# A change to a kernel

A Trainium2 kernel in raw Bass. Each change is traced through the code before it is run; then its result is given, and at the end why.

## The inputs

From the reference program:

~~~python
kernel_name = 'mk_xattn_ffn_d1_seqx_r8_6b2e9e'
~~~

The reference program's inputs, by name, type and shape:

~~~text
x: float32 [32, 128, 128]
ctx_1024: float32 [32, 128, 128]
L0_xattn_Wq: float32 [128, 128]
L0_xattn_bq: float32 [128]
L0_xattn_Wk: float32 [128, 128]
L0_xattn_bk: float32 [128]
L0_xattn_Wv: float32 [128, 128]
L0_xattn_bv: float32 [128]
L0_xattn_Wo: float32 [128, 128]
L0_xattn_bo: float32 [128]
L0_ffn_wqkv: float32 [2, 128, 1536]
L0_ffn_q_scale: float32 [2, 64]
L0_ffn_k_scale: float32 [2, 64]
L0_ffn_wo: float32 [2, 512, 128]
L0_ffn_ln_g: float32 [2, 128]
L0_ffn_ln_b: float32 [2, 128]
L0_ffn_w1: float32 [2, 128, 682]
L0_ffn_b1: float32 [2, 682]
L0_ffn_w2: float32 [2, 341, 128]
L0_ffn_b2: float32 [2, 128]
~~~

## The kernel

This version passes the check below. Parts that the changes do not touch are left out, as marked.

~~~python
from contextlib import ExitStack
import concourse.bass as bass
from concourse import mybir
fp32 = mybir.dt.float32
bf16 = mybir.dt.bfloat16
ALU = mybir.AluOpType
ACT = mybir.ActivationFunctionType
AX = mybir.AxisListType
LEAD = 4
class Signal:
    def __init__(self, sem, per):
        self.sem, self.per = sem, per
def after(signal, g, k=None):
    return (g + LEAD) * signal.per + (signal.per if k is None else k)
# ... lines 15 to 23 left out
def build(nc, ins, out):
    x, ctx_in = ins["x"], ins["ctx_1024"]
    NS, T, D = x.shape
    HX, DX = 16, 8
    HL, DL = 8, 64
    LAYERS = ins["L0_ffn_wqkv"].shape[0]
    INNER = HL * DL
    HID = ins["L0_ffn_w2"].shape[1]
    NJ = (HID + 127) // 128
    REST = HID - 128 * (NJ - 1)
    CH = 4
# ... lines 35 to 40 stand in the diff
    with ExitStack() as ctx:
        def sb(name, shape, dt=fp32):
            return ctx.enter_context(nc.sbuf_tensor(name, shape, dt))
        def signal(name, per=1):
            return Signal(ctx.enter_context(nc.semaphore(name)), per)
        x_all = sb("x_all", [128, NS, D])
        y_all = sb("y_all", [128, NS, D])
        ident = sb("ident", [128, 128])
        identb = sb("identb", [128, 128], bf16)
        shiftm = sb("shiftm", [128, 128])
        bandm = sb("bandm", [128, CH * 128], bf16)
        ropex = sb("ropex", [128, 2, DX])
# ... lines 53 to 59 stand in the diff
        biasx = sb("biasx", [128, 3 * D])
        box = sb("box", [128, D])
        wqkv = sb("wqkv", [128, 3 * INNER])
        wol = sb("wol", [128, INNER // 128, D])
        w1 = sb("w1", [128, 2 * HID])
        w2 = sb("w2", [128, NJ, D])
        b1 = sb("b1", [128, 2, NJ])
        lgb = sb("lgb", [128, 2])
        ctxb = sb("ctxb", [128, 2, D])
# ... lines 69 to 76 left out
        xn = sb("xn", [128, 2, D])
        hT = sb("hT", [128, 2, 2, 128])
        raw = sb("raw", [128, 2, 2, INNER])
        sq = sb("sq", [128, 2 * INNER])
        ss = sb("ss", [128, 2, 2 * HL])
        ssc = sb("ssc", [128, 2 * HL])
        rn = sb("rn", [128, 2, 2 * HL])
        t1 = sb("t1", [128, 2, 2, INNER])
# ... lines 85 to 95 stand in the diff
        oT = sb("oT", [128, INNER])
        yb = sb("yb", [128, 2, D])
        gate = sb("gate", [128, 2, NJ, 128])
        hid = sb("hid", [128, 2, NJ, 128])
        ps = ctx.enter_context(nc.psum_tensor("ps", [128, 8, 512], fp32))
        S = lambda n: ctx.enter_context(nc.semaphore(n))
        shift_zero, const_in, wx_loaded, setup_v, setup_t, setup_e = S("shift_zero"), S("const_in"), S("wx_loaded"), S("setup_v"), S("setup_t"), S("setup_e")
        x_in = [S("x_in0"), S("x_in1")]
        ctx_in_sem = [S("ctx_in0"), S("ctx_in1")]
        wl_in, wf_in, tab_ready, out_add, out_done = S("wl_in"), S("wf_in"), S("tab_ready"), S("out_add"), S("out_done")
        settled = S("settled")
        x_stat, x_mv, x_ve, x_rstd, x_norm = (signal(n) for n in ("x_stat", "x_mv", "x_ve", "x_rstd", "x_norm"))
# ... lines 108 to 116 stand in the diff
        l_yb, l_ht, l_htc = signal("l_yb"), signal("l_ht"), signal("l_htc", 2)
        l_qk, l_vp = signal("l_qk"), signal("l_vp")
        l_raw, l_sq, l_v, l_ss, l_ssc, l_rn = (signal(n) for n in ("l_raw", "l_sq", "l_v", "l_ss", "l_ssc", "l_rn"))
        l_t2, l_t1, l_add, l_rot = signal("l_t2", 2), signal("l_t1"), signal("l_add"), signal("l_rot")
        l_qkt, l_qktc = signal("l_qkt"), signal("l_qktc")
        l_s, l_max, l_sub, l_exp, l_pt, l_ptc, l_pv, l_rsum, l_o = (
            signal(n, HL // CH) for n in ("l_s", "l_max", "l_sub", "l_exp", "l_pt", "l_ptc", "l_pv", "l_rsum", "l_o"))
        l_ot, l_otc, l_wo = signal("l_ot"), signal("l_otc"), signal("l_wo")
        y_attn = signal("y_attn")
        f_yb, f_sh, f_stat, f_mv, f_ve, f_rstd = (signal(n) for n in ("f_yb", "f_sh", "f_stat", "f_mv", "f_ve", "f_rstd"))
        f_norm, f_t, f_tc, f_w1 = signal("f_norm", 2), signal("f_t"), signal("f_tc"), signal("f_w1", 2)
        f_gate, f_hid, f_w2 = signal("f_gate", NJ), signal("f_hid", NJ), signal("f_w2")
        def begin(eng, *signals):
            for s in signals:
                eng.sem_inc(s.sem, LEAD * s.per)
        def rows(j):
            return 128 if j < NJ - 1 else REST
        def bc(ap, shape):
            return ap.to_broadcast(shape)
        def settle(eng):
            eng.sem_inc(settled, 1)
# ... lines 138 to 147 stand in the diff
                eng.dma_start(wx_in[:, i, :], ins["L0_xattn_" + name]).then_inc(wx_loaded, 16)
            for dst, src in consts:
                eng.dma_start(dst, src).then_inc(const_in, 16)
            for i, name in enumerate(("bq", "bk", "bv")):
                eng.dma_start(biasx[:, i * D:(i + 1) * D],
                              ins["L0_xattn_" + name].partition_broadcast(128)).then_inc(const_in, 16)
            eng.dma_start(box[:, :], ins["L0_xattn_bo"].partition_broadcast(128)).then_inc(const_in, 16)
# ... lines 155 to 216 left out
                eng.dma_start(out[c * n:(c + 1) * n, :, :].rearrange("s t d -> t s d"),
                              x_all[:, c * n:(c + 1) * n, :]).then_inc(out_done, 16)
# ... lines 219 to 225 stand in the diff
            for i in range(4):
# ... lines 227 to 283 stand in the diff
                    mm.then_inc(x_pv.sem, 1)
                def o_T():
                    g = t - X_WEIGH
                    eng.wait_ge(x_o.sem, after(x_o, g))
                    eng.transpose(ps[:, 7, 256:384], o_sb[:, 0:128], ident[:, :]).then_inc(x_ot.sem, 1)
                def project_out():
                    g = t - X_WEIGH
                    eng.wait_ge(x_otc.sem, after(x_otc, g))
# ... lines 292 to 326 stand in the diff
            with eng.Fori(0, LAYERS) as layer:
                base = layer * NS
                def step_l(t, p, active):
                    def tokens_T():
                        g, b = base + t - L_PROJ, (p - L_PROJ) % 2
                        eng.wait_ge(l_yb.sem, after(l_yb, g))
                        eng.wait_ge(l_htc.sem, after(l_htc, g - 1))
                        eng.transpose(ps[:, 0, 0:128], yb[:, b, :], ident[:, :]).then_inc(l_ht.sem, 1)
                    def project_qk():
                        g, b = base + t - L_PROJ, (p - L_PROJ) % 2
                        eng.wait_ge(l_htc.sem, after(l_htc, g))
                        eng.wait_ge(l_sq.sem, after(l_sq, g - 1))
                        for c in range(2):
                            mm = eng.matmul(ps[:, 1 + c, :], hT[:, b, 0, :], wqkv[:, c * INNER:(c + 1) * INNER],
                                            start=True, stop=True)
                        mm.then_inc(l_qk.sem, 1)
# ... lines 343 to 348 left out
                    def qk_T():
                        g, b = base + t - L_SCORE, (p - L_SCORE) % 2
                        eng.wait_ge(l_rot.sem, after(l_rot, g))
                        eng.wait_ge(l_sub.sem, after(l_sub, g - 1))
                        for i in range(2 * INNER // 128):
                            mm = eng.transpose(ps[:, 4 + i // 4, (i % 4) * 128:(i % 4 + 1) * 128],
                                               rot[:, b, i * 128:(i + 1) * 128], ident[:, :])
                        mm.then_inc(l_qkt.sem, 1)
                    def scores():
# ... lines 358 to 361 left out
                        for h in range(HL):
# ... lines 363 to 365 left out
                            mm = eng.matmul(ps[:, 4 + c, s * 128:(s + 1) * 128], q, k,
# ... lines 367 to 369 left out
                    def prob_T(c):
                        g, b = base + t - L_WEIGH, (p - L_WEIGH) % 2
                        eng.wait_ge(l_exp.sem, after(l_exp, g, c + 1))
                        if c == 0:
                            eng.wait_ge(l_otc.sem, after(l_otc, g - 1))
                        else:
                            eng.wait_ge(y_attn.sem, after(y_attn, g - 1))
                        for h in range(c * CH, (c + 1) * CH):
                            mm = eng.transpose(ps[:, 6 + c, (h % CH) * 128:(h % CH + 1) * 128],
                                               prob[:, b, h, :], ident[:, :])
                        mm.then_inc(l_pt.sem, 1)
                    def weigh(c):
                        g, b = base + t - L_WEIGH, (p - L_WEIGH) % 2
                        eng.wait_ge(l_ptc.sem, after(l_ptc, g, c + 1))
                        if c == 0:
                            eng.wait_ge(l_v.sem, after(l_v, g))
                        for s in range(CH):
                            mm = eng.matmul(ps[:, 6 + c, s * (DL + 1):(s + 1) * (DL + 1)],
                                            probT[:, c * CH + s, :], vl[:, b, 2 * s + c, :], start=True, stop=True)
                        mm.then_inc(l_pv.sem, 1)
                    def o_T():
                        g = base + t - L_WEIGH
                        eng.wait_ge(l_o.sem, after(l_o, g))
                        for i in range(INNER // 128):
                            mm = eng.transpose(ps[:, 6, i * 128:(i + 1) * 128],
                                               o_sb[:, i * 128:(i + 1) * 128], ident[:, :])
                        mm.then_inc(l_ot.sem, 1)
                    def project_out():
# ... lines 398 to 400 left out
                        for i in range(NB):
                            mm = eng.matmul(ps[:, 7, 0:128], oT[:, i * 128:(i + 1) * 128], wol[:, i, :],
# ... lines 403 to 427 left out
                def step_f(t, p, active):
# ... lines 429 to 439 left out
                    def expand():
# ... lines 441 to 443 left out
                        for half, bank in ((1, 3 + 4 * b), (0, 2 + 4 * b)):
                            for j in range(NJ):
                                lo = half * HID + 128 * j
                                mm = eng.matmul(ps[0:rows(j), bank, j * 128:(j + 1) * 128],
                                                w1[:, lo:lo + rows(j)], hT[:, b, 0, :], start=True, stop=True)
                            mm.then_inc(f_w1.sem, 1)
                    def contract():
# ... lines 451 to 453 left out
                        for j in range(NJ):
                            k = rows(j) + (j == NJ - 1)
                            mm = eng.matmul(ps[:, 4, 0:128], hid[0:k, b, j, :], w2[0:k, j, :],
                                            start=(j == 0), stop=(j == NJ - 1))
                        mm.then_inc(f_w2.sem, 1)
# ... lines 459 to 465 left out
                        tokens_T()
                eng.wait_ge(wf_in, (layer + 1) * (16 * N_WF_IN))
# ... lines 468 to 474 stand in the diff
            def step_x(t, p, active):
                def tokens_T():
                    g, b = t - X_PROJ, (p - X_PROJ) % 2
# ... lines 478 to 528 stand in the diff
                def step_l(t, p, active):
                    def tokens_T():
# ... lines 531 to 533 left out
                        H = D // 2
                        eng.activation(hT[0:H, b, 0, :], ps[0:H, 0, 0:128], ACT.Copy).then_inc(l_htc.sem, 1)
                        eng.activation(hT[H:D, b, 0, 1:128], ps[H:D, 0, 0:127], ACT.Copy).then_inc(l_htc.sem, 1)
                    def prob_T(c):
                        g = base + t - L_WEIGH
                        eng.wait_ge(l_pt.sem, after(l_pt, g, c + 1))
                        eng.wait_ge(l_pv.sem, after(l_pv, g - 1, c + 1))
                        eng.activation(probT[:, c * CH:(c + 1) * CH, :].rearrange("p a b -> p (a b)"),
                                       ps[:, 6 + c, :], ACT.Copy).then_inc(l_ptc.sem, 1)
# ... lines 543 to 560 left out
                    def qk_T():
                        g, b = base + t - L_SCORE, (p - L_SCORE) % 2
                        eng.wait_ge(l_qkt.sem, after(l_qkt, g))
                        eng.wait_ge(l_s.sem, after(l_s, g - 2))
                        eng.activation(qkT[:, b, :], ps[:, 4:6, :].rearrange("p a b -> p (a b)"), ACT.Copy)\
                           .then_inc(l_qktc.sem, 1)
                    def exps(c):
                        g, b = base + t - L_SCORE, (p - L_SCORE) % 2
                        eng.wait_ge(l_sub.sem, after(l_sub, g, c + 1))
                        s = prob[:, b, c * CH:(c + 1) * CH, :].rearrange("p a b -> p (a b)")
                        eng.activation(s, s, ACT.Exp, scale=SCALE_L).then_inc(l_exp.sem, 1)
# ... lines 572 to 613 left out
                        tokens_T()
                eng.wait_ge(wf_in, (layer + 1) * (16 * N_WF_IN))
# ... lines 616 to 622 stand in the diff
            eng.memset(vx[:, :, :, :], 1.0).then_inc(setup_v, 1)
            eng.memset(vl[:, :, :, :], 1.0).then_inc(setup_v, 1)
            eng.memset(hid[:, :, :, :], 1.0).then_inc(setup_v, 1)
# ... lines 626 to 631 stand in the diff
            def step_x(t, p, active):
                def stats(k):
                    g, b = t - X_STAT, (p - X_STAT) % 2
                    if k == 0:
                        eng.wait_ge(x_in[b], 8 * (g - b + 2))
                        settle(eng)
                        eng.bn_stats(st[:, b, 0, :], x_all[:, bass.ds(t, 1), :]).then_inc(x_stat.sem, 1)
                    if k == 1:
                        eng.wait_ge(x_stat.sem, after(x_stat, g))
                        settle(eng)
                        eng.bn_aggr(mv[:, b, :], st[:, b, 0, :]).then_inc(x_mv.sem, 1)
                    if k == 2:
                        eng.wait_ge(x_mv.sem, after(x_mv, g))
                        eng.wait_ge(x_rstd.sem, after(x_rstd, g - 2))
                        eng.tensor_scalar(ve[:, b, :], mv[:, b, 1:2], EPS, None, ALU.add).then_inc(x_ve.sem, 1)
                def normalise():
                    g, b = t - X_PROJ, (p - X_PROJ) % 2
                    eng.wait_ge(x_rstd.sem, after(x_rstd, g))
                    eng.wait_ge(x_tr.sem, after(x_tr, g - 2))
                    eng.tensor_scalar(xn[:, b, :].unsqueeze(1), x_all[:, bass.ds(g, 1), :], mv[:, b, 0:1],
                                      rstd[:, b, :], ALU.subtract, ALU.mult).then_inc(x_norm.sem, 1)
                def bias_qk():
# ... lines 654 to 688 stand in the diff
                    o = ps[:, 7, 0:HX * (DX + 1)].rearrange("p (h d) -> p h d", d=DX + 1)
                    eng.reciprocal(rsum[:, :].unsqueeze(2), o[:, :, DX:DX + 1]).then_inc(x_rsum.sem, 1)
                def o_norm():
                    g = t - X_WEIGH
                    o = ps[:, 7, 0:HX * (DX + 1)].rearrange("p (h d) -> p h d", d=DX + 1)
                    eng.wait_ge(x_rsum.sem, after(x_rsum, g))
                    eng.wait_ge(x_ot.sem, after(x_ot, g - 1))
                    eng.tensor_tensor(o_sb[:, 0:128].rearrange("p (h d) -> p h d", d=DX), o[:, :, 0:DX],
                                      bc(rsum[:, :].unsqueeze(2), [128, HX, DX]), ALU.mult).then_inc(x_o.sem, 1)
# ... lines 698 to 717 left out
                def normalise_y():
                    g, b = t - X_Y, (p - X_Y) % 2
                    eng.wait_ge(x_rstd2.sem, after(x_rstd2, g))
                    eng.tensor_scalar(y_all[:, bass.ds(g, 1), :], x_all[:, bass.ds(g, 1), :],
                                      mv2[:, b, 0:1], rstd2[:, b, :], ALU.subtract, ALU.mult).then_inc(y_in.sem, 1)
                if active(X_PROJ):
# ... lines 724 to 727 left out
                    stats2(0)
                if active(X_STAT):
# ... lines 730 to 755 stand in the diff
                    bias_qk()
                if active(X_WEIGH):
                    o_norm()
                if active(X_ROT):
                    bias_v()
                if active(X_WEIGH):
                    residual()
            pipeline(eng, step_x, NS, X_Y)
            with eng.Fori(0, LAYERS) as layer:
# ... lines 765 to 771 left out
                def step_l(t, p, active):
# ... lines 773 to 802 left out
                    def maxima(c):
                        g, b = base + t - L_SCORE, (p - L_SCORE) % 2
                        eng.wait_ge(l_s.sem, after(l_s, g, c + 1))
                        eng.tensor_reduce(top[:, b, c * CH:(c + 1) * CH],
                                          ps[:, 4 + c, :].rearrange("p (h k) -> p h k", k=128), AX.X, ALU.max)\
                           .then_inc(l_max.sem, 1)
                    def subtract(c):
                        g, b = base + t - L_SCORE, (p - L_SCORE) % 2
                        eng.wait_ge(l_max.sem, after(l_max, g, c + 1))
                        eng.wait_ge(l_pt.sem, after(l_pt, g - 2, c + 1))
                        eng.tensor_tensor(prob[:, b, c * CH:(c + 1) * CH, :],
                                          ps[:, 4 + c, :].rearrange("p (h k) -> p h k", k=128),
                                          bc(top[:, b, c * CH:(c + 1) * CH].unsqueeze(2), [128, CH, 128]),
                                          ALU.subtract).then_inc(l_sub.sem, 1)
# ... lines 817 to 915 left out
            for c in range(4):
                part = x_all[:, c * n:(c + 1) * n, :]
# ... lines 918 to 924 stand in the diff
                def inv_std():
                    g, b = t - X_STAT, (p - X_STAT) % 2
                    eng.wait_ge(x_ve.sem, after(x_ve, g))
                    eng.wait_ge(x_norm.sem, after(x_norm, g - 2))
                    eng.tensor_tensor(rstd[:, b, :], ve[:, b, :], nhalf[:, 0:1], ALU.pow).then_inc(x_rstd.sem, 1)
                def rotary():
                    g, b = t - X_ROT, (p - X_ROT) % 2
                    eng.wait_ge(x_bias.sem, after(x_bias, g))
                    eng.wait_ge(x_rot.sem, after(x_rot, g - 2))
                    r = raw[:, 0, 0, 0:256].rearrange("p (h d) -> p h d", d=DX)
                    u = t1[:, b, 0, 0:256].rearrange("p (h d) -> p h d", d=DX)
                    w = t2[:, b, 0, 0:256].rearrange("p (h d) -> p h d", d=DX)
                    H2, NH = DX // 2, 2 * HX
                    eng.tensor_tensor(u, r, bc(ropex[:, 0:1, :], [128, NH, DX]), ALU.mult).then_inc(x_t.sem, 1)
                    eng.tensor_tensor(w[:, :, 0:H2], r[:, :, H2:DX], bc(ropex[:, 1:2, 0:H2], [128, NH, H2]),
# ... lines 940 to 951 stand in the diff
                    eng.wait_ge(x_norm.sem, after(x_norm, g))
                    eng.tensor_tensor(xi, xi, box[:, :].unsqueeze(1), ALU.add).then_inc(x_bo.sem, 1)
                def inv_std2():
                    g, b = t - X_Y, (p - X_Y) % 2
# ... lines 956 to 970 stand in the diff
                def step_l(t, p, active):
                    def copy_y():
# ... lines 973 to 975 left out
                        settle(eng)
                        eng.tensor_copy(yb[:, b:b + 1, :], y_all[:, bass.ds(t - L_PROJ, 1), :]).then_inc(l_yb.sem, 1)
                    def rotary():
                        g, b = base + t - L_ROT, (p - L_ROT) % 2
                        H2 = DL // 2
                        eng.wait_ge(l_raw.sem, after(l_raw, g))
                        eng.wait_ge(l_add.sem, after(l_add, g - 2))
                        r = raw[:, b, :, :].rearrange("p a (h d) -> p a h d", d=DL)
                        w = t2[:, b, :, :].rearrange("p a (h d) -> p a h d", d=DL)
                        for dst, src in ((slice(0, H2), slice(H2, DL)), (slice(H2, DL), slice(0, H2))):
                            eng.tensor_tensor(w[:, :, :, dst], r[:, :, :, src],
                                              bc(tab[:, 1:4:2, dst].unsqueeze(2), [128, 2, HL, H2]), ALU.mult)\
                               .then_inc(l_t2.sem, 1)
# ... lines 989 to 1023 left out
def constants(T, DX, HX, DL):
    import numpy as np
    f = np.float32
    ident = np.eye(128, dtype=f)
# ... lines 1028 to 1035 left out
    ropex = np.stack([np.cos(ang), np.sin(ang) * sign], axis=1)
    half = np.arange(0, DL, 2, dtype=f)
    inv = (f(1.0) / f(10000.0) ** (half / f(DL))).astype(f)
    ang = t[:, None] * inv[None, :]
    ang = np.concatenate([ang, ang], axis=-1).astype(f)
    base = (half + f(0.4 * DL)) / f(1.4 * DL)
    power = (t - f(T // 2)) / f(32.0)
    scale = (base[None, :] ** power[:, None]).astype(f)
    scale = np.concatenate([scale, scale], axis=-1)
# ... lines 1045 to 1053 stand in the diff
    from concourse.bass_utils import run_bass_kernel_spmd
    nc = bacc.Bacc("TRN2", target_bir_lowering=False, num_devices=1)
    arrays = {name: np.ascontiguousarray(inputs[name]) for name in _INS}
    arrays.update({k: np.ascontiguousarray(v) for k, v in constants(128, 8, 16, 64).items()})
    ins = {name: nc.dram_tensor(name + "_dram", a.shape, mybir.dt.from_np(a.dtype), kind="ExternalInput").ap()
           for name, a in arrays.items()}
    out = nc.dram_tensor("out_dram", inputs["x"].shape, fp32, kind="ExternalOutput").ap()
    build(nc, ins, out)
    r = run_bass_kernel_spmd(nc, [{name + "_dram": a for name, a in arrays.items()}], core_ids=[0])
    return r.results[0]["out_dram"]
~~~

## The check

Each version is built for the chip and then run in the instruction-level simulator with its race detector on. The run must end, and the outputs must be finite and agree with the reference within bounds. A version can fail by a data race, a semaphore race, a deadlock, NaN or inf, wrong values, a read of memory that it has not written, or a refusal by the build. The simulator fills memory that was never written with NaN and refuses most reads of bytes that still belong to an earlier tile. The race detector takes semaphore waits and drains, with what follows from them, as order. Queue order serves between TensorE's matmuls and transposes, except in the row-tile case below; on another engine it does not order a compute instruction's write after an earlier compute instruction's read, whatever the distance. It also counts as data races, when nothing orders them, two engines on one PSUM bank and 32-partition quadrant, reads included; two matmuls from different row tiles of one tiling mode into one bank and quadrant; and two Pool instructions in which different Q7 cores both read or both write the same 16 partitions, the cores being counted from each operand's start partition. A wait on an engine's compute instruction covers its earlier compute instructions. Most reads of SBUF or PSUM bytes last written under another tensor's name are refused, padding included.

## Change 1, to the kernel above

~~~diff
--- before.py
+++ after.py
@@ -35,6 +35,9 @@
     EPS = 1e-5
     SCALE_X = float(DX) ** -0.5
     SCALE_L = 8.0
+    NG, GW, SLOTS = HX // 2, 2 * DX, 6
+    KG = SLOTS * GW
+    HIGH, MID, LOW = (slice(0, 3), slice(2, 5)), (slice(3, 6, 2), slice(0, 6, 5)), (4, 1)
     X_STAT, X_PROJ, X_ROT, X_SCORE, X_WEIGH, X_Y = range(6)
     L_PROJ, L_ROT, L_SCORE, L_WEIGH = range(4)
     F_STAT, F_NORM, F_UP, F_DOWN = range(4)
@@ -53,7 +56,9 @@
         ropel = sb("ropel", [128, 4, DL])
         scales = sb("scales", [128, 4, DL])
         tab = sb("tab", [128, 4, DL])
-        hmask = sb("hmask", [128, HX])
+        gmask = sb("gmask", [128, 2])
+        selin = sb("selin", [3 * HX, HX])
+        sel = sb("sel", [3 * HX, HX, 128], bf16)
         nhalf = sb("nhalf", [128, 2 * HL])
         wx_in = sb("wx_in", [128, 4, D])
         wx = sb("wx", [128, 4, D])
@@ -85,11 +90,17 @@
         t2 = sb("t2", [128, 2, 2, INNER])
         rot = sb("rot", [128, 2, 2 * INNER])
         qkT = sb("qkT", [128, 2, 2 * INNER])
-        kx = sb("kx", [128, 2, HX, 128])
+        parts = sb("parts", [128, 2, 2, NG, SLOTS, GW], bf16)
+        rest = sb("rest", [128, 2 * D])
+        qx = sb("qx", [KG, 2, NG, 128], bf16)
+        kx = sb("kx", [KG, 2, NG, 2, 128], bf16)
+        topp = sb("topp", [128, 3, HX], bf16)
+        topr = sb("topr", [128, HX])
+        topT = sb("topT", [3 * HX, 128], bf16)
         vx = sb("vx", [128, 2, HX, DX + 1])
         vl = sb("vl", [128, 2, HL, DL + 1])
         top = sb("top", [128, 2, HX])
-        prob = sb("prob", [128, 2, HX, 128])
+        prob = sb("prob", [128, 2, HL, 128])
         probT = sb("probT", [128, HX, 128])
         rsum = sb("rsum", [128, HX])
         o_sb = sb("o_sb", [128, INNER])
@@ -108,9 +119,11 @@
         x_tr, x_trc, x_proj, x_vproj = (signal(n) for n in ("x_tr", "x_trc", "x_proj", "x_vproj"))
         x_bias, x_v = signal("x_bias"), signal("x_v")
         x_t, x_rot, x_bo = signal("x_t", 3), signal("x_rot"), signal("x_bo")
-        x_qkt, x_qc, x_kx = signal("x_qkt"), signal("x_qc"), signal("x_kx")
-        x_s, x_max, x_sub, x_exp = (signal(n, HX // CH) for n in ("x_s", "x_max", "x_sub", "x_exp"))
-        x_pt, x_ptc, x_pv = (signal(n, HX // CH) for n in ("x_pt", "x_ptc", "x_pv"))
+        x_hi, x_rest, x_mid, x_lo = signal("x_hi", 2), signal("x_rest"), signal("x_mid", 2), signal("x_lo", 2)
+        x_qkt, x_qkc = signal("x_qkt", 4), signal("x_qkc", 4)
+        x_s, x_max = signal("x_s", HX // CH), signal("x_max", HX // CH)
+        x_topp, x_topt, x_toptc = signal("x_topp", 4), signal("x_topt"), signal("x_toptc")
+        x_st, x_exp, x_pv = (signal(n, HX // CH) for n in ("x_st", "x_exp", "x_pv"))
         x_rsum, x_o, x_ot, x_otc, x_wo, x_res = (signal(n) for n in ("x_rsum", "x_o", "x_ot", "x_otc", "x_wo", "x_res"))
         x_stat2, x_mv2, x_ve2, x_rstd2 = (signal(n) for n in ("x_stat2", "x_mv2", "x_ve2", "x_rstd2"))
         y_in = signal("y_in")
@@ -138,10 +151,10 @@
         block = ctx.enter_context(nc.Block())
         consts = [(ident[:, :], ins["c_ident"]), (shiftm[:, :], ins["c_shift"]),
                   (sq[:, 0:128], ins["c_band"]), (ropex[:, :, :], ins["c_ropex"]), (ropel[:, :, :], ins["c_ropel"]),
-                  (hmask[:, :], ins["c_hmask"])]
+                  (gmask[:, :], ins["c_gmask"]), (selin[:, :], ins["c_sel"])]
         N_CONST = len(consts) + 4
         N_WL, N_WF_IN = 2 + 6, 4 + 2 * NJ + 2
-        N_SETUP = 7
+        N_SETUP = 8
         @block.sync
         def _(eng):
             for i, name in enumerate(("Wq", "Wk", "Wv", "Wo")):
@@ -219,7 +232,7 @@
             eng.wait_ge(out_done, 16 * OUT_CHUNKS)
         @block.tensor
         def _(eng):
-            begin(eng, x_tr, x_proj, x_vproj, x_qkt, x_s, x_pt, x_pv, x_ot, x_wo,
+            begin(eng, x_tr, x_proj, x_vproj, x_qkt, x_s, x_topt, x_st, x_pv, x_ot, x_wo,
                   l_ht, l_qk, l_vp, l_qkt, l_s, l_pt, l_pv, l_ot, l_wo, f_sh, f_t, f_w1, f_w2)
             eng.wait_ge(wx_loaded, 64)
             eng.wait_ge(const_in, 16 * N_CONST)
@@ -227,57 +240,69 @@
                 mm = eng.transpose(ps[:, 0, i * 128:(i + 1) * 128], wx_in[:, i, :], ident[:, :])
             mm.then_inc(setup_t, 1)
             eng.wait_ge(setup_e, 1)
+            eng.wait_ge(setup_v, N_SETUP)
             def step_x(t, p, active):
                 def project_in():
                     g, b = t - X_PROJ, (p - X_PROJ) % 2
                     eng.wait_ge(x_norm.sem, after(x_norm, g))
                     eng.wait_ge(ctx_in_sem[b], 8 * (g - b + 2))
                     eng.wait_ge(x_trc.sem, after(x_trc, g - 1))
-                    eng.transpose(ps[:, 0, 0:128], xn[:, b, :], ident[:, :])
-                    eng.transpose(ps[:, 0, 128:256], ctxb[:, b, :], ident[:, :]).then_inc(x_tr.sem, 1)
+                    eng.wait_ge(x_v.sem, after(x_v, g - 2))
+                    eng.wait_ge(x_bias.sem, after(x_bias, g - 1))
+                    eng.transpose(ps[:, 1, 0:128], xn[:, b, :], ident[:, :])
+                    eng.transpose(ps[:, 1, 128:256], ctxb[:, b, :], ident[:, :]).then_inc(x_tr.sem, 1)
                 def project_qk():
                     g, b = t - X_PROJ, (p - X_PROJ) % 2
                     eng.wait_ge(x_trc.sem, after(x_trc, g))
-                    eng.wait_ge(x_bias.sem, after(x_bias, g - 1))
-                    eng.wait_ge(x_v.sem, after(x_v, g - 2))
-                    eng.matmul(ps[:, 1, 0:128], hT[:, b, 0, :], wx[:, 0, :], start=True, stop=True)
-                    eng.matmul(ps[:, 1, 128:256], hT[:, b, 1, :], wx[:, 1, :], start=True, stop=True)\
+                    eng.matmul(ps[:, 1, 256:384], hT[:, b, 0, :], wx[:, 0, :], start=True, stop=True)
+                    eng.matmul(ps[:, 1, 384:512], hT[:, b, 1, :], wx[:, 1, :], start=True, stop=True)\
                        .then_inc(x_proj.sem, 1)
                 def project_v():
                     g, b = t - X_ROT, (p - X_ROT) % 2
                     eng.wait_ge(x_v.sem, after(x_v, g - 1))
                     eng.wait_ge(x_bias.sem, after(x_bias, g))
-                    eng.matmul(ps[:, 1, 256:384], hT[:, b, 1, :], wx[:, 2, :], start=True, stop=True)\
+                    if active(X_PROJ):
+                        eng.wait_ge(x_trc.sem, after(x_trc, g + 1))
+                    eng.matmul(ps[:, 1, 0:128], hT[:, b, 1, :], wx[:, 2, :], start=True, stop=True)\
                        .then_inc(x_vproj.sem, 1)
-                def qk_T():
-                    g, b = t - X_ROT, (p - X_ROT) % 2
-                    eng.wait_ge(x_rot.sem, after(x_rot, g))
-                    eng.wait_ge(x_qc.sem, after(x_qc, g - 1))
-                    eng.transpose(ps[:, 2, 0:128], rot[:, b, 0:128], ident[:, :])
-                    eng.transpose(ps[:, 2, 128:256], rot[:, b, 128:256], ident[:, :]).then_inc(x_qkt.sem, 1)
+                def parts_T(i):
+                    g, b = t - X_SCORE, (p - X_SCORE) % 2
+                    eng.wait_ge(x_lo.sem, after(x_lo, g))
+                    eng.wait_ge(x_qkc.sem, after(x_qkc, g - 1, i + 3))
+                    for n in range(4):
+                        mm = eng.matmul(ps[0:KG, 2 + i % 2, n * 128:(n + 1) * 128],
+                                        parts[:, b, i // 2, (i % 2) * 4 + n, :, :].rearrange("p s d -> p (s d)"),
+                                        identb[:, :], start=True, stop=True)
+                    mm.then_inc(x_qkt.sem, 1)
                 def scores(c):
                     g, b = t - X_SCORE, (p - X_SCORE) % 2
+                    eng.wait_ge(x_qkc.sem, after(x_qkc, g, 3 + c // 2))
+                    eng.wait_ge(x_max.sem, after(x_max, g - 1, c + 3))
+                    for n in range(2):
+                        mm = eng.matmul(ps[:, 4 + c % 2, n * 256:(n + 1) * 256], qx[:, b, 2 * c + n, :],
+                                        kx[:, b, 2 * c + n, :, :].rearrange("p a b -> p (a b)"), start=True, stop=True)
+                    mm.then_inc(x_s.sem, 1)
+                def maxima_T():
+                    g = t - X_WEIGH
+                    eng.wait_ge(x_topp.sem, after(x_topp, g))
+                    eng.wait_ge(x_res.sem, after(x_res, g - 1))
+                    eng.matmul(ps[0:3 * HX, 7, 256:384], topp[:, :, :].rearrange("p s h -> p (s h)"), identb[:, :],
+                               start=True, stop=True).then_inc(x_topt.sem, 1)
+                def scores_T(c):
+                    g, b = t - X_WEIGH, (p - X_WEIGH) % 2
                     if c == 0:
-                        eng.wait_ge(x_qc.sem, after(x_qc, g))
-                        eng.wait_ge(x_kx.sem, after(x_kx, g))
-                    eng.wait_ge(x_sub.sem, after(x_sub, g - 1, c + 3))
-                    eng.matmul(ps[:, 3 + c % 2, :], qkT[:, b, 0:128],
-                               kx[:, b, c * CH:(c + 1) * CH, :].rearrange("p a b -> p (a b)"),
-                               start=True, stop=True).then_inc(x_s.sem, 1)
-                def prob_T(c):
+                        eng.wait_ge(x_toptc.sem, after(x_toptc, g))
+                    eng.wait_ge(x_exp.sem, after(x_exp, g - 1, c + 3))
+                    for h in range(c * CH, (c + 1) * CH):
+                        dst = ps[:, 6 * (1 - c % 2), (h % CH) * 128:(h % CH + 1) * 128]
+                        eng.matmul(dst, sel[:, h, :], topT[:, :], start=True, stop=False)
+                        mm = eng.matmul(dst, kx[:, b, h // 2, h % 2, :], qx[:, b, h // 2, :], start=False, stop=True)
+                    mm.then_inc(x_st.sem, 1)
+                def weigh(c):
                     g, b = t - X_WEIGH, (p - X_WEIGH) % 2
                     eng.wait_ge(x_exp.sem, after(x_exp, g, c + 1))
-                    eng.wait_ge(x_ptc.sem, after(x_ptc, g - 1, c + 3))
-                    for h in range(CH):
-                        mm = eng.transpose(ps[:, 5 + c % 2, h * 128:(h + 1) * 128],
-                                           prob[:, b, c * CH + h, :], ident[:, :])
-                    mm.then_inc(x_pt.sem, 1)
-                def weigh(c):
-                    g, b = t - X_WEIGH, (p - X_WEIGH) % 2
-                    eng.wait_ge(x_ptc.sem, after(x_ptc, g, c + 1))
                     if c == 0:
                         eng.wait_ge(x_v.sem, after(x_v, g))
-                        eng.wait_ge(x_res.sem, after(x_res, g - 1))
                     for h in range(c * CH, (c + 1) * CH):
                         mm = eng.matmul(ps[:, 7, h * (DX + 1):(h + 1) * (DX + 1)], probT[:, h, :],
                                         vx[:, b, h, :], start=True, stop=True)
@@ -292,35 +317,42 @@
                     eng.matmul(ps[:, 7, 384:512], oT[:, 0:128], wx[:, 3, :], start=True, stop=True)\
                        .then_inc(x_wo.sem, 1)
                 if active(X_SCORE):
-                    scores(0)
-                if active(X_WEIGH):
-                    prob_T(0)
-                if active(X_SCORE):
-                    scores(1)
-                if active(X_WEIGH):
-                    prob_T(1)
+                    parts_T(0)
+                    parts_T(1)
                 if active(X_PROJ):
                     project_in()
                 if active(X_WEIGH):
+                    maxima_T()
+                if active(X_SCORE):
+                    parts_T(2)
+                if active(X_WEIGH):
+                    scores_T(0)
+                if active(X_SCORE):
+                    parts_T(3)
+                if active(X_WEIGH):
+                    scores_T(1)
                     weigh(0)
-                if active(X_ROT):
-                    qk_T()
+                if active(X_SCORE):
+                    scores(0)
+                if active(X_WEIGH):
+                    scores_T(2)
+                    weigh(1)
+                if active(X_SCORE):
+                    scores(1)
+                if active(X_WEIGH):
+                    scores_T(3)
+                    weigh(2)
                 if active(X_SCORE):
                     scores(2)
                 if active(X_WEIGH):
-                    prob_T(2)
-                    weigh(1)
+                    weigh(3)
                 if active(X_SCORE):
                     scores(3)
-                if active(X_WEIGH):
-                    prob_T(3)
-                    weigh(2)
                 if active(X_ROT):
                     project_v()
                 if active(X_PROJ):
                     project_qk()
                 if active(X_WEIGH):
-                    weigh(3)
                     o_T()
                     project_out()
             pipeline(eng, step_x, NS, X_Y)
@@ -468,7 +500,7 @@
                 pipeline(eng, step_f, NS, F_DOWN)
         @block.scalar
         def _(eng):
-            begin(eng, x_trc, x_qc, x_exp, x_ptc, x_otc, l_htc, l_raw, l_sq, l_v, l_qktc, l_exp, l_ptc, l_otc,
+            begin(eng, x_trc, x_hi, x_qkc, x_toptc, x_exp, x_otc, l_htc, l_raw, l_sq, l_v, l_qktc, l_exp, l_ptc, l_otc,
                   f_tc, f_gate)
             eng.wait_ge(setup_t, 1)
             eng.activation(wx[:, :, :].rearrange("p a b -> p (a b)"), ps[:, 0, :], ACT.Copy).then_inc(setup_e, 1)
@@ -478,51 +510,65 @@
                     eng.wait_ge(x_tr.sem, after(x_tr, g))
                     eng.wait_ge(x_proj.sem, after(x_proj, g - 2))
                     eng.wait_ge(x_vproj.sem, after(x_vproj, g - 2))
-                    eng.activation(hT[:, b, :, :].rearrange("p a b -> p (a b)"), ps[:, 0, 0:256], ACT.Copy)\
+                    eng.activation(hT[:, b, :, :].rearrange("p a b -> p (a b)"), ps[:, 1, 0:256], ACT.Copy)\
                        .then_inc(x_trc.sem, 1)
-                def qk_T():
+                def high_parts(i):
                     g, b = t - X_ROT, (p - X_ROT) % 2
-                    eng.wait_ge(x_qkt.sem, after(x_qkt, g))
-                    eng.wait_ge(x_s.sem, after(x_s, g - 2))
-                    eng.wait_ge(x_kx.sem, after(x_kx, g - 2))
-                    eng.activation(qkT[:, b, 0:256], ps[:, 2, 0:256], ACT.Copy).then_inc(x_qc.sem, 1)
+                    eng.wait_ge(x_rot.sem, after(x_rot, g))
+                    eng.wait_ge(x_qkt.sem, after(x_qkt, g - 2))
+                    eng.activation(parts[:, b, i, :, HIGH[i], :],
+                                   bc(rot[:, b, i * D:(i + 1) * D].rearrange("p (g d) -> p g d", d=GW).unsqueeze(2),
+                                      [128, NG, 3, GW]), ACT.Copy).then_inc(x_hi.sem, 1)
+                def parts_T(i):
+                    g, b = t - X_SCORE, (p - X_SCORE) % 2
+                    eng.wait_ge(x_qkt.sem, after(x_qkt, g, i + 1))
+                    eng.wait_ge(x_st.sem, after(x_st, g - 2))
+                    n = 4 * (i % 2)
+                    src = ps[0:KG, 2 + i % 2, :].rearrange("p (g t) -> p g t", t=128)
+                    if i < 2:
+                        eng.activation(qx[:, b, n:n + 4, :], src, ACT.Copy).then_inc(x_qkc.sem, 1)
+                    else:
+                        eng.activation(kx[:, b, n:n + 4, 0, :], src, ACT.Copy, scale=gmask[0:KG, 0:1])
+                        eng.activation(kx[:, b, n:n + 4, 1, :], src, ACT.Copy, scale=gmask[0:KG, 1:2])\
+                           .then_inc(x_qkc.sem, 1)
+                def maxima_T():
+                    g = t - X_WEIGH
+                    eng.wait_ge(x_topt.sem, after(x_topt, g))
+                    eng.wait_ge(x_st.sem, after(x_st, g - 1))
+                    eng.activation(topT[:, :], ps[0:3 * HX, 7, 256:384], ACT.Copy).then_inc(x_toptc.sem, 1)
                 def exps(c):
-                    g, b = t - X_SCORE, (p - X_SCORE) % 2
-                    eng.wait_ge(x_sub.sem, after(x_sub, g, c + 1))
-                    s = prob[:, b, c * CH:(c + 1) * CH, :].rearrange("p a b -> p (a b)")
-                    eng.activation(s, s, ACT.Exp, scale=SCALE_X).then_inc(x_exp.sem, 1)
-                def prob_T(c):
                     g = t - X_WEIGH
-                    eng.wait_ge(x_pt.sem, after(x_pt, g, c + 1))
+                    eng.wait_ge(x_st.sem, after(x_st, g, c + 1))
                     eng.wait_ge(x_pv.sem, after(x_pv, g - 1, c + 1))
                     eng.activation(probT[:, c * CH:(c + 1) * CH, :].rearrange("p a b -> p (a b)"),
-                                   ps[:, 5 + c % 2, :], ACT.Copy).then_inc(x_ptc.sem, 1)
+                                   ps[:, 6 * (1 - c % 2), :], ACT.Exp, scale=SCALE_X).then_inc(x_exp.sem, 1)
                 def o_T():
                     g = t - X_WEIGH
                     eng.wait_ge(x_ot.sem, after(x_ot, g))
                     eng.wait_ge(x_wo.sem, after(x_wo, g - 1))
                     eng.activation(oT[:, 0:128], ps[:, 7, 256:384], ACT.Copy).then_inc(x_otc.sem, 1)
-                if active(X_WEIGH):
-                    prob_T(0)
-                    prob_T(1)
+                if active(X_SCORE):
+                    parts_T(0)
+                    parts_T(1)
+                if active(X_WEIGH):
+                    maxima_T()
                 if active(X_PROJ):
                     tokens_T()
+                if active(X_SCORE):
+                    parts_T(2)
+                if active(X_WEIGH):
+                    exps(0)
+                if active(X_SCORE):
+                    parts_T(3)
+                if active(X_WEIGH):
+                    exps(1)
                 if active(X_ROT):
-                    qk_T()
-                if active(X_SCORE):
-                    exps(0)
-                if active(X_WEIGH):
-                    prob_T(2)
-                if active(X_SCORE):
-                    exps(1)
-                if active(X_WEIGH):
-                    prob_T(3)
-                if active(X_SCORE):
+                    high_parts(0)
+                    high_parts(1)
+                if active(X_WEIGH):
                     exps(2)
-                if active(X_WEIGH):
+                    exps(3)
                     o_T()
-                if active(X_SCORE):
-                    exps(3)
             pipeline(eng, step_x, NS, X_Y)
             with eng.Fori(0, LAYERS) as layer:
                 base = layer * NS
@@ -616,7 +662,7 @@
                 pipeline(eng, step_f, NS, F_DOWN)
         @block.vector
         def _(eng):
-            begin(eng, x_stat, x_mv, x_ve, x_norm, x_bias, x_v, x_rot, x_max, x_sub, x_rsum, x_o, x_res,
+            begin(eng, x_stat, x_mv, x_ve, x_norm, x_bias, x_v, x_rot, x_rest, x_mid, x_lo, x_max, x_rsum, x_o, x_res,
                   x_stat2, x_mv2, x_ve2, y_in, l_ss, l_t1, l_add, l_rot, l_max, l_sub, l_rsum, l_o, y_attn,
                   f_stat, f_mv, f_ve, f_norm, f_hid)
             eng.memset(nhalf[:, :], -0.5).then_inc(setup_v, 1)
@@ -626,6 +672,7 @@
             eng.memset(rot[:, :, :], 0.0).then_inc(setup_v, 1)
             eng.wait_ge(const_in, 16 * N_CONST)
             eng.tensor_copy(identb[:, :], ident[:, :]).then_inc(setup_v, 1)
+            eng.tensor_copy(sel[:, :, :], bc(selin[:, :].unsqueeze(2), [3 * HX, HX, 128])).then_inc(setup_v, 1)
             eng.tensor_copy(bandm[:, :].rearrange("p (a b) -> p a b", a=CH),
                             bc(sq[:, 0:128].unsqueeze(1), [128, CH, 128])).then_inc(setup_v, 1)
             eng.wait_ge(setup_v, N_SETUP)
@@ -654,35 +701,48 @@
                     g = t - X_PROJ
                     eng.wait_ge(x_proj.sem, after(x_proj, g))
                     eng.wait_ge(x_t.sem, after(x_t, g - 1))
-                    eng.tensor_tensor(raw[:, 0, 0, 0:256], ps[:, 1, 0:256], biasx[:, 0:256], ALU.add)\
+                    eng.tensor_tensor(raw[:, 0, 0, 0:256], ps[:, 1, 256:512], biasx[:, 0:256], ALU.add)\
                        .then_inc(x_bias.sem, 1)
                 def bias_v():
                     g, b = t - X_ROT, (p - X_ROT) % 2
                     eng.wait_ge(x_vproj.sem, after(x_vproj, g))
                     eng.wait_ge(x_pv.sem, after(x_pv, g - 2))
-                    eng.tensor_tensor(vx[:, b, :, 0:DX], ps[:, 1, 256:384].rearrange("p (h d) -> p h d", d=DX),
+                    eng.tensor_tensor(vx[:, b, :, 0:DX], ps[:, 1, 0:128].rearrange("p (h d) -> p h d", d=DX),
                                       biasx[:, 256:384].rearrange("p (h d) -> p h d", d=DX), ALU.add)\
                        .then_inc(x_v.sem, 1)
                 def rotate():
                     g, b = t - X_ROT, (p - X_ROT) % 2
                     eng.wait_ge(x_t.sem, after(x_t, g))
-                    eng.wait_ge(x_qkt.sem, after(x_qkt, g - 2))
+                    eng.wait_ge(x_rest.sem, after(x_rest, g - 2))
                     eng.tensor_tensor(rot[:, b, 0:256], t1[:, b, 0, 0:256], t2[:, b, 0, 0:256], ALU.add)\
                        .then_inc(x_rot.sem, 1)
+                def remainder():
+                    g, b = t - X_ROT, (p - X_ROT) % 2
+                    eng.wait_ge(x_hi.sem, after(x_hi, g))
+                    eng.wait_ge(x_lo.sem, after(x_lo, g - 1))
+                    eng.tensor_tensor(rest[:, :].rearrange("p (a g d) -> p a g d", a=2, d=GW),
+                                      rot[:, b, 0:256].rearrange("p (a g d) -> p a g d", a=2, d=GW),
+                                      parts[:, b, :, :, 2, :], ALU.subtract).then_inc(x_rest.sem, 1)
+                def middle_parts(i):
+                    g, b = t - X_ROT, (p - X_ROT) % 2
+                    eng.wait_ge(x_rest.sem, after(x_rest, g))
+                    eng.tensor_copy(parts[:, b, i, :, MID[i], :],
+                                    bc(rest[:, i * D:(i + 1) * D].rearrange("p (g d) -> p g d", d=GW).unsqueeze(2),
+                                       [128, NG, 2, GW])).then_inc(x_mid.sem, 1)
+                def low_parts(i):
+                    g, b = t - X_ROT, (p - X_ROT) % 2
+                    eng.wait_ge(x_mid.sem, after(x_mid, g, i + 1))
+                    eng.tensor_tensor(parts[:, b, i, :, LOW[i], :],
+                                      rest[:, i * D:(i + 1) * D].rearrange("p (g d) -> p g d", d=GW),
+                                      parts[:, b, i, :, 5, :], ALU.subtract).then_inc(x_lo.sem, 1)
                 def maxima(c):
                     g, b = t - X_SCORE, (p - X_SCORE) % 2
                     eng.wait_ge(x_s.sem, after(x_s, g, c + 1))
+                    if c == 0:
+                        eng.wait_ge(x_topp.sem, after(x_topp, g - 2))
                     eng.tensor_reduce(top[:, b, c * CH:(c + 1) * CH],
-                                      ps[:, 3 + c % 2, :].rearrange("p (h k) -> p h k", k=128), AX.X, ALU.max)\
+                                      ps[:, 4 + c % 2, :].rearrange("p (h k) -> p h k", k=128), AX.X, ALU.max)\
                        .then_inc(x_max.sem, 1)
-                def subtract(c):
-                    g, b = t - X_SCORE, (p - X_SCORE) % 2
-                    eng.wait_ge(x_max.sem, after(x_max, g, c + 1))
-                    eng.wait_ge(x_pt.sem, after(x_pt, g - 2, c + 1))
-                    eng.tensor_tensor(prob[:, b, c * CH:(c + 1) * CH, :],
-                                      ps[:, 3 + c % 2, :].rearrange("p (h k) -> p h k", k=128),
-                                      bc(top[:, b, c * CH:(c + 1) * CH].unsqueeze(2), [128, CH, 128]),
-                                      ALU.subtract).then_inc(x_sub.sem, 1)
                 def inv_sums():
                     g = t - X_WEIGH
                     eng.wait_ge(x_pv.sem, after(x_pv, g))
@@ -730,26 +790,28 @@
                     stats(1)
                 if active(X_Y):
                     stats2(1)
-                if active(X_SCORE):
-                    maxima(0)
                 if active(X_STAT):
                     stats(2)
                 if active(X_Y):
                     stats2(2)
-                if active(X_SCORE):
-                    maxima(1)
-                    subtract(0)
                 if active(X_ROT):
                     rotate()
-                if active(X_SCORE):
-                    subtract(1)
-                    maxima(2)
                 if active(X_Y):
                     normalise_y()
                 if active(X_SCORE):
+                    maxima(0)
+                if active(X_ROT):
+                    remainder()
+                    middle_parts(0)
+                    middle_parts(1)
+                if active(X_SCORE):
+                    maxima(1)
+                if active(X_ROT):
+                    low_parts(0)
+                    low_parts(1)
+                if active(X_SCORE):
+                    maxima(2)
                     maxima(3)
-                    subtract(2)
-                    subtract(3)
                 if active(X_WEIGH):
                     inv_sums()
                 if active(X_PROJ):
@@ -918,7 +980,7 @@
                 eng.tensor_tensor(part, part, y_all[:, c * n:(c + 1) * n, :], ALU.add).then_inc(out_add, 1)
         @block.gpsimd
         def _(eng):
-            begin(eng, x_rstd, x_t, x_kx, x_bo, x_rstd2, l_yb, l_ssc, l_rn, l_t2, f_yb, f_rstd)
+            begin(eng, x_rstd, x_t, x_topp, x_bo, x_rstd2, l_yb, l_ssc, l_rn, l_t2, f_yb, f_rstd)
             eng.wait_ge(setup_v, N_SETUP)
             eng.wait_ge(const_in, 16 * N_CONST)
             def step_x(t, p, active):
@@ -940,12 +1002,19 @@
                                       ALU.mult).then_inc(x_t.sem, 1)
                     eng.tensor_tensor(w[:, :, H2:DX], r[:, :, 0:H2], bc(ropex[:, 1:2, H2:DX], [128, NH, H2]),
                                       ALU.mult).then_inc(x_t.sem, 1)
-                def spread_k():
-                    g, b = t - X_ROT, (p - X_ROT) % 2
-                    eng.wait_ge(x_qc.sem, after(x_qc, g))
-                    eng.wait_ge(x_s.sem, after(x_s, g - 2))
-                    eng.tensor_tensor(kx[:, b, :, :], bc(qkT[:, b, 128:256].unsqueeze(1), [128, HX, 128]),
-                                      bc(hmask[:, :].unsqueeze(2), [128, HX, 128]), ALU.mult).then_inc(x_kx.sem, 1)
+                def split_maxima():
+                    g, b = t - X_WEIGH, (p - X_WEIGH) % 2
+                    eng.wait_ge(x_max.sem, after(x_max, g))
+                    eng.wait_ge(x_topt.sem, after(x_topt, g - 1))
+                    settle(eng)
+                    eng.tensor_copy(topp[:, 0, :], top[:, b, :]).then_inc(x_topp.sem, 1)
+                    eng.wait_ge(x_topp.sem, after(x_topp, g, 1))
+                    eng.tensor_tensor(topr[:, :], top[:, b, :], topp[:, 0, :], ALU.subtract).then_inc(x_topp.sem, 1)
+                    eng.wait_ge(x_topp.sem, after(x_topp, g, 2))
+                    settle(eng)
+                    eng.tensor_copy(topp[:, 1, :], topr[:, :]).then_inc(x_topp.sem, 1)
+                    eng.wait_ge(x_topp.sem, after(x_topp, g, 3))
+                    eng.tensor_tensor(topp[:, 2, :], topr[:, :], topp[:, 1, :], ALU.subtract).then_inc(x_topp.sem, 1)
                 def add_bo():
                     g = t - X_ROT
                     xi = x_all[:, bass.ds(g, 1), :]
@@ -956,15 +1025,15 @@
                     eng.wait_ge(x_ve2.sem, after(x_ve2, g))
                     eng.wait_ge(y_in.sem, after(y_in, g - 2))
                     eng.tensor_tensor(rstd2[:, b, :], ve2[:, b, :], nhalf[:, 0:1], ALU.pow).then_inc(x_rstd2.sem, 1)
-                if active(X_ROT):
-                    rotary()
-                    add_bo()
+                if active(X_WEIGH):
+                    split_maxima()
                 if active(X_STAT):
                     inv_std()
                 if active(X_Y):
                     inv_std2()
                 if active(X_ROT):
-                    spread_k()
+                    rotary()
+                    add_bo()
             pipeline(eng, step_x, NS, X_Y)
             with eng.Fori(0, LAYERS) as layer:
                 base = layer * NS
@@ -1045,9 +1114,10 @@
     sign = np.concatenate([-np.ones(DL // 2, f), np.ones(DL // 2, f)])
     cos, sin = np.cos(ang), np.sin(ang) * sign
     ropel = np.stack([cos * scale, sin * scale, cos / scale, sin / scale], axis=1)
-    hmask = (np.arange(128)[:, None] // DX == np.arange(HX)[None, :]).astype(f)
+    gmask = (np.arange(128)[:, None] // DX % 2 == np.arange(2)[None, :]).astype(f)
+    sel = -(np.arange(3 * HX)[:, None] % HX == np.arange(HX)[None, :]).astype(f)
     return {"c_ident": ident, "c_shift": shift, "c_band": band, "c_ropex": ropex.astype(f),
-            "c_ropel": ropel.astype(f), "c_hmask": hmask}
+            "c_ropel": ropel.astype(f), "c_gmask": gmask, "c_sel": sel}
 def kernel(**inputs):
     import numpy as np
     import concourse.bacc as bacc
~~~

### Trace

1. Hunks in order.
- Constants: NG=8, GW=16, SLOTS=6, KG=96, slot selectors HIGH, MID, LOW.
- `hmask` gives way to `gmask`, `selin`, `sel`.
- New `parts`, `rest`, `qx`, `kx` (bf16), `topp`, `topr`, `topT`; `prob` halves.
- Signals: x_hi, x_rest, x_mid, x_lo, x_qkt/x_qkc (4), x_topp (4), x_topt, x_toptc, x_st; x_qc, x_kx, x_sub, x_pt, x_ptc go.
- One more constant DMA; N_SETUP=8.
- TensorE: `setup_v` wait; bank 1 holds tokens, q, k, v; `parts_T` banks 2/3; `scores` 4/5; `maxima_T` bank 7; `scores_T` 6/0; `weigh` loses its x_res wait.
- TensorE order.
- ScalarE `begin`, new functions, order.
- VectorE `begin`, `sel` copy, new functions, order.
- GpSimd `begin`, `split_maxima`, order.
- `constants`: gmask, sel.

2. Counts. Old N_SETUP=7: printed are nhalf, vx, vl, hid, rot, identb, bandm, which make 7; `sel` makes 8. Each new signal is begun by its producer alone, and increments match `per`: x_hi 2, x_mid 2, x_lo 2, x_qkt 4, x_qkc 4 (one per i), x_topp 4, x_st 4. `after(s, g-1, c+3)` with per 4 equals (g+4)*4+c-1: chunk c-2 of tile g. For g=0, c=0 that is 15, below the primed 16; c=2 asks 17, chunk 0 done. This fits the two-bank rotations.

3. Slots. q: high {0,1,2}, mid {3,5}, low {4}. k: high {2,3,4}, mid `slice(0,6,5)` = {0,5}, low {1}. Products per slot: hi·mid, hi·lo, hi·hi, mid·hi, lo·hi, mid·mid. All six slots are written on both sides; slot 2 is high and slot 5 is mid for both, as `remainder` and `low_parts` read them. Row r=s*16+d, and `r // 8 % 2` picks the head inside the group. `scores(c)` gives heads 4c..4c+3 in order, matching `top[:, b, c*CH:...]`. `sel[r,h,:]` = -1 where r%16==h subtracts the three parts of the query's maximum along columns. `scores_T` yields [key, query], which `weigh` needs as `probT`. The arithmetic holds to about fp32 precision.

4. PSUM flags. In `scores_T` each head's start/stop pair is adjacent, so the next `start=True` clears bits only of finished groups. The Trainium skill, "PSUM — Partial Sum Buffer", states that a first matmul clears bits, not data. K=48 against K=96: both start at partition 0, so two different row tiles of one mode do not arise. Outputs are at most 256 columns.

5. Bank 1, step t. `project_in(g)` waits x_v(g-2), the `bias_v` of step t-1, and x_bias(g-1). ScalarE `tokens_T(g)` reads after x_tr(g), so after those VectorE reads. `project_v(g-1)` waits x_trc(g) while X_PROJ is active; in the drain step x_bias(NS-1) implies x_proj and x_trc(NS-1). `bias_qk(g)` waits x_proj(g), which covers the earlier `project_v` and follows x_trc(g). `bias_v(g-1)` waits x_vproj only, yet `project_qk(g)` writes bank 1 directly after `project_v`. Does `bias_v` overlap it? The printed VectorE order is `inv_sums`, `bias_qk`, `o_norm`, `bias_v`; `bias_qk`'s x_proj(g) wait precedes `bias_v` on the queue and closes it.

6. Bank 7. `maxima_T(g)` waits x_res(g-1). `residual` is left out; it is last in VectorE's step. The ScalarE `o_T(g-1)` read precedes x_otc, `project_out`, x_wo. `weigh(0)` waits x_exp(g,1), which follows x_st and x_toptc(g), so the topT copy is done; the x_res wait it lost now sits earlier, in `maxima_T`. `o_T` follows x_o; ScalarE's read follows x_ot. Ordered throughout.

7. Banks 2/3, 4/5, 6/0. Each reuse waits the reader two chunks back (x_qkc, x_max, x_exp). x_qkc is on the second kx activation, covering the first. Bank 0's setup read is closed by `setup_e`. `scores(c)` waits x_qkc(g,3+c//2): c=0,1 need groups 0–3 (i=2), c=2,3 groups 4–7 (i=3). Correct.

8. SBUF reuse.
- `parts[b]`: `high_parts(g)` waits x_qkt(g-2), which follows x_lo(g-2); mid and low writes follow x_hi(g).
- `rest`: `remainder` waits x_lo(g-1).
- `rot[b]`: `rotate` waits x_rest(g-2), implying x_hi(g-2).
- `qx`/`kx[b]`: wait x_st(g-2), covering the earlier `scores(g-2)`.
- `top[b]`: `maxima(0)` waits x_topp(g-2), reached early in the same step.
- `topp`, `topr`: x_topt(g-1) implies x_topp(g-1).
- `topT`: x_st(g-1). `probT`: x_pv(g-1,c+1).
GpSimd operands all start at partition 0, with waits between the instructions of `split_maxima`. None touches PSUM.

9. Deadlock, middle step (proj t-1, rot t-2, score t-3, weigh t-4). TensorE `parts_T(0,1)` need x_lo from step t-1. `project_in` needs `normalise`; its place at VectorE's head is partly left out. `maxima_T` needs `split_maxima`, GpSimd's first work, waiting only on step t-1. ScalarE `high_parts` needs `rotate`, which needs `rotary`, queued after `inv_std` and `inv_std2`; these need `stats(2)` and `stats2(2)`, both ahead of `rotate`. `rotary` needs x_bias of step t-1. `normalise_y` needs `inv_std2`, available. TensorE `scores_T(2)` needs `exps(0)`, `weigh(1)` needs `exps(1)`, `weigh(2)` needs `exps(2)` behind `high_parts`, which depends on nothing later in TensorE. `scores(2)` needs `maxima(0)`, `scores(3)` needs `maxima(1)` behind `remainder`, which needs x_hi. `project_qk` precedes `o_T`, so `bias_qk` then `o_norm` resolve. No cycle. `inv_std(g)` now runs in step g for `normalise` in step g+1.

10. Hand-over to `step_l`. In the printed lines it writes bank 0 (`tokens_T`), 1–2, 4–5, 6–7. `l_yb` follows `inv_std2` of the last tile on GpSimd's queue, whose x_ve2 wait brings the whole last tile chain through x_res: exps, maxima and copies of all tiles precede. The waits of `copy_y` are left out. `qkT` and `prob` are now used only there, `prob` with h<8, within HL. `rot[:, b]` read by `high_parts` precedes that chain.

11. Legality and space. Matmul operands pair bf16 with bf16; rearranged slices are contiguous. `scale=gmask[0:KG, 0:1]` is a pointer operand, which the Trainium skill, "ScalarE: Activation LUTs", allows. The broadcast activation has three free dims, as does `remainder`. bf16 outputs go to SBUF only. Space per partition: parts 6144, qx 4096, sel 4096, rest 1024 added; kx drops 16384→8192 and prob 16384→8192: no growth. Every x_max, x_exp and x_lo value has a single producer in order.

12. Weighing. No certain fault appears in the printed lines. The riskiest access is `bias_v` reading bank 1 next to `project_qk`, closed by `bias_qk`'s `eng.wait_ge(x_proj.sem, after(x_proj, g))`. Residual risk is a race in omitted lines, then a build refusal. The version is expected to pass.

Verdict before the run: it passes the check (chance of passing: 77 in 100).

### Result

The version passed the check.

## Why change 1 passed

A near version failed with a data race:

~~~text
PsumBankConflict: PSUM bank conflict (core 0): DVE READ(ps) and the earlier PE WRITE(ps) both use PSUM bank 1, partitions 0-31, and nothing orders them: the earlier instruction is PE instruction #13 and engine DVE is only synchronized with PE instructions through #12.
Prior Instruction I-300 :  PE Matmult wait:S[x_bias]>=5 out=[dt.float32@ps_set+512:[[4096, 128], [1, 128]]] in=[dt.float32@wx_set+256:[[512, 128], [1, 128]], dt.float32@hT_set+128:[[512, 128], [1, 128]]] start_tensor_calc=True stop_tensor_calc=True tile_size=(128, 128) tile_position=(0, 0)  update:S[x_vproj]++1
[cut]
~~~

From that version to this one:

~~~diff
--- before.py
+++ after.py
@@ -260,5 +260,8 @@
                 def project_v():
                     g, b = t - X_ROT, (p - X_ROT) % 2
+                    eng.wait_ge(x_v.sem, after(x_v, g - 1))
                     eng.wait_ge(x_bias.sem, after(x_bias, g))
+                    if active(X_PROJ):
+                        eng.wait_ge(x_trc.sem, after(x_trc, g + 1))
                     eng.matmul(ps[:, 1, 0:128], hT[:, b, 1, :], wx[:, 2, :], start=True, stop=True)\
                        .then_inc(x_vproj.sem, 1)
@@ -346,8 +349,8 @@
                 if active(X_SCORE):
                     scores(3)
+                if active(X_ROT):
+                    project_v()
                 if active(X_PROJ):
                     project_qk()
-                if active(X_ROT):
-                    project_v()
                 if active(X_WEIGH):
                     o_T()
~~~

The change puts tokens, q, k and v all into PSUM bank 1, which TensorE writes while ScalarE and VectorE read it. The check counts two engines on one bank and quadrant as a race, whatever the columns. The Trainium skill, "PSUM — Partial Sum Buffer", states the same for the chip: disjoint columns of one bank and quadrant still collide.

In the near version `project_qk()` came before `project_v()`. The message names the writer, I-300, waiting on x_bias>=5 and updating x_vproj: `project_v` of tile 0, since `after(x_bias, 0)` = (0+4)*1+1 = 5. It writes columns 0:128 of bank 1. The VectorE reader is cut from the message. The printed lines fix it: `bias_v` waits on x_vproj and so covers #13, and four setup transposes plus two transposes and two matmuls for each of tiles 0 and 1 make #12 the last matmul of `project_qk` of tile 1. The reader is `bias_qk` of tile 1, reading `ps[:, 1, 256:512]` after x_proj. That wait reached `project_qk` (#12), not the later #13.

The passing order issues `project_v()` before `project_qk()`, so `eng.wait_ge(x_proj.sem, after(x_proj, g))` covers the v matmul too. Moved forward, `project_v` no longer inherits `project_qk`'s x_trc wait. The added `eng.wait_ge(x_trc.sem, after(x_trc, g + 1))` keeps it from overwriting tokens before ScalarE copies them; dropping that line alone was not run. The kernel before the change also held q, k and v in bank 1 and was protected by the same order.

The trace in hindsight. Step 5 decided it: "`bias_qk(g)` waits x_proj(g), which covers the earlier `project_v`" is the order the near version lacked, and the step also named the x_trc wait on `project_v`. Two false statements had no effect on the verdict. Step 8 says x_topp(g-2) is reached early in the same step; `split_maxima` of tile g-2 runs in step g+2, one step before `maxima(0)` of tile g in step g+3. Step 5 says `bias_v` waits x_vproj only; it also waits on x_pv, which comes from `weigh(3)`, issued before `project_v`, and so does not cover `project_qk`. Steps 6 (`residual`), 9 (the place of `normalise`) and 10 (the waits of `copy_y`) rested on left-out lines. The run settles those doubts, the build's acceptance of the new operands and the accuracy of the three-part bf16 split, for the simulator only.

To carry over. When several matmul results are packed into one PSUM bank, check for each VectorE or ScalarE read of that bank that the TensorE instruction it waits on (or that an earlier wait on its queue reached) is issued after every other write to the bank in that step, unless that write itself waits for the read. When a matmul is moved earlier, check which waits it used to inherit from the instruction before it.
